# A change to a kernel

A Trainium2 kernel in raw Bass. Each change is traced through the code before it is run; then its result is given, and at the end why.

## The inputs

The reference program's inputs, by name, type and shape:

~~~text
x: float32 [64, 64, 1024]
itok_B_78_3631: int32 [64]
itok_B_0_7: int32 [64]
itok_B_2182_4065: int32 [64]
_lenS: int32 [64]
L0_cond_log_dt: float32 [64]
L0_cond_C: float32 [64, 64, 2]
L0_cond_log_A_real: float32 [64, 64]
L0_cond_A_imag: float32 [64, 64]
L0_cond_D: float32 [64]
L1_cond_W_sess: float32 [8, 64, 128]
L1_cond_b_sess: float32 [8, 128]
L1_cond_W2: float32 [128, 64]
L1_cond_b2: float32 [64]
~~~

## The kernel

This version passes the check below. Parts that the changes do not touch are left out, as marked.

~~~python
import math
from contextlib import ExitStack
import concourse.bass as bass
from concourse import mybir
# ... lines 5 to 10 stand in the diff
N = 64
HID, SESS = 128, 8
P = 128
CH = T // P
# ... lines 15 to 28 stand in the diff
    eng.wait_ge(sem, value)
def build_program(nc, x, len1, sid, len2, chans, log_dt, cc, log_a, a_imag, dskip, w_sess, b_sess, w2, b2, out):
    kr = nc.dram_tensor("kr", (C, KPAD), F32, kind="Internal").ap()
    x_rows = x.rearrange("b c t -> (b c) t")
    out_rows = out.rearrange("b c t -> (b c) t")
    toeplitz = bass.AP(kr.tensor, 0, [[KPAD, C], [1, P], [1, T]])
    ctx = ExitStack()
    early = ExitStack()
    late = ExitStack()
    with ctx:
        def sb(name, shape, dt=F32, where=ctx):
            return where.enter_context(nc.sbuf_tensor(name, shape, dt))
# ... lines 41 to 101 stand in the diff
        wbl = sb("wbl", [P, 2, 2, HID], F32R)
# ... lines 103 to 136 stand in the diff
        wh_done = sem("wh_done")
        wl_done = sem("wl_done")
        conv_done = sem("conv_done")
        y_done = sem("y_done")
        xn_loaded = [sem(f"xn_loaded{n}") for n in range(2)]
        ys_loaded = [sem(f"ys_loaded{n}") for n in range(2)]
        wg_loaded = [sem(f"wg_loaded{n}") for n in range(2)]
        wb_zero = sem("wb_zero")
        wbh_done = sem("wbh_done")
        wbl_done = sem("wbl_done")
        t2_done = sem("t2_done")
        xc_done = sem("xc_done")
        xch_done = sem("xch_done")
# ... lines 150 to 155 left out
        out_done = sem("out_done")
        stored = [sem(f"stored{n}") for n in range(2)]
        block = ctx.enter_context(nc.Block())
        STEPS = 2 * PAIRS
        def steps_of(eng, step):
            for k in (2, 3):
                step(-1, k)
            for k in range(4):
                step(0, k)
            with eng.Fori(1, STEPS // 4 - 1) as i:
                for k in range(4):
# ... lines 167 to 226 stand in the diff
                sp.dma_start(ys[:, m % 2, :, :].rearrange("p i n -> p (i n)"),
                             y[:, bass.ds(q, 1), :, :, :].rearrange("p q i b c -> p (q i b c)")
                             ).then_inc(ys_loaded[m % 2], 16)
                need(sp, xc_done, i * 4 + (2 * m - 2))
                sp.dma_start(xin[:, m % 2, :], x_rows[bass.ds(i * (2 * P) + m * P, P), :]
# ... lines 232 to 238 stand in the diff
                sp.wait_ge(out_done, i * 4 + (2 * m + 2))
                sp.dma_start(out_rows[bass.ds(i * (2 * P) + m * P, P), :], z[:, m % 2, :]
# ... lines 241 to 246 stand in the diff
                for m in range(2):
                    if not isinstance(i, int) or 2 * i + m + 2 < PAIRS:
                        load_pair(i, m + 2)
                    if not isinstance(i, int) or 2 * i + m > 0:
                        store_pair(i - (1 - m), 1 - m)
            moves2(0)
            with sp.Fori(1, PAIRS // 2 - 1) as i:
                moves2(i)
            moves2(PAIRS // 2 - 1)
            store_pair(PAIRS // 2 - 1, 1)
            for n in range(2):
                sp.wait_ge(stored[n], 16 * (PAIRS // 2))
        @block.gpsimd
        def _(pool):
            nc.gpsimd.memset(dplace[:], 0.0)
            nc.gpsimd.memset(zrow[:], 0.0).then_inc(d_zero, 1)
            nc.gpsimd.memset(ones[:], 1.0).then_inc(ident_done, 1)
            pool.wait_ge(ident_done, 1)
            nc.gpsimd.affine_select(out=ident[:], in_=ones[:], compare_op=ALU.is_equal, fill=0.0, base=0,
                                    pattern=[[-1, P]], channel_multiplier=1).then_inc(ident_done, 1)
            nc.gpsimd.iota(exps_i[:, 0, :], pattern=[[-1, RAD]], base=RAD - 1, channel_multiplier=0).then_inc(iota_done, 1)
            nc.gpsimd.iota(exps_i[:, 1, :], pattern=[[-RAD, RAD]], base=RAD * (RAD - 1),
                           channel_multiplier=0).then_inc(iota_done, 1)
            nc.gpsimd.iota(time_i[:], pattern=[[P, CH]], base=P - 1, channel_multiplier=-1).then_inc(iota_done, 1)
            nc.gpsimd.iota(row_i[:], pattern=[[1, T]], base=0, channel_multiplier=0).then_inc(iota_done, 1)
            for n in range(2):
                pool.wait_ge(iota_done, 4 + n)
                nc.gpsimd.iota(chan_i[n * C:(n + 1) * C, :], pattern=[[0, 1]], base=0,
# ... lines 275 to 280 stand in the diff
                pool.wait_ge(z_done, i * 4 + (k + 1))
                half = slice((k % 2) * HALF, (k % 2 + 1) * HALF)
                m = (k // 2) % 2
                nc.gpsimd.tensor_tensor(z[:, m, half], z[:, m, half], xc[:, m, half], ALU.add).then_inc(out_done, 1)
            for k in range(4):
                step(0, k)
            with pool.Fori(1, STEPS // 4 - 1) as i:
                for k in range(4):
                    step(i, k)
            for k in range(4):
# ... lines 291 to 333 stand in the diff
                need(act, mm1_done, i * 4 + (2 * m - 2))
                q = i * 2 + m
                for b in range(2):
                    part = slice(b * C, (b + 1) * C)
                    nc.scalar.activation(wbh[part, m % 2, b, :], wg[part, m % 2, :], ACT.Copy,
                                         scale=cmask[part, bass.ds(q, 1)]).then_inc(wbh_done, 1)
            act.wait_ge(wb_zero, 4)
            def step(i, k):
                if isinstance(i, int) and 4 * i + k == -2:
                    split_sess(0, 0)
                if exists(i, k) and k % 2 == 0 and exists(i, k + 2):
                    split_sess(i, k // 2 + 1)
                if exists(i, k + 2):
                    act.wait_ge(xc_done, i * 4 + (k + 3))
                    need(act, mm1_done, i * 4 + (k + 1))
                    m = ((k + 2) // 2) % 2
                    half = slice((k % 2) * HALF, (k % 2 + 1) * HALF)
                    nc.scalar.copy(xch[:, k % 2, :], xc[:, m, half]).then_inc(xch_done, 1)
                if exists(i, k + 1):
                    n = (k + 1) % 2
                    act.wait_ge(tables_done, 1)
                    act.wait_ge(mm1_done, i * 4 + (k + 2))
                    need(act, mm2_done, i * 4 + k)
                    for b in range(2):
                        col = i * 4 + (2 * ((k + 1) // 2) + b)
                        nc.scalar.activation(hid[:, n, b, :], ps_h[:, n, b, :], ACT.Gelu,
                                             bias=bias_t[:, bass.ds(col, 1)]).then_inc(hid_done, 1)
            steps_of(act, step)
        @block.vector
        def _(dve):
            steps = [0]
            def link(ins):
# ... lines 366 to 373 stand in the diff
                nc.vector.memset(phase[part, 1:2], v + 0.25)
# ... lines 375 to 384 stand in the diff
            link(TS(s[10], s[2], 0.5, 0.25, ALU.mult, ALU.add))
            TS(s[9], s[10], MAGIC, -MAGIC, ALU.add, ALU.add)
            link(TS(s[8], s[8], -MAGIC, None, ALU.add))
            STT(s[3], s[2], 0.5, s[8], ALU.mult, ALU.subtract)
            TT(s[4], s[10], s[9], ALU.subtract).then_inc(red_half, 1)
            TT(s[11], s[0], s[0], ALU.mult)
            link(TT(s[12], ai[:], ai[:], ALU.mult))
            link(TT(s[11], s[11], s[12], ALU.add))
            link(nc.vector.reciprocal(s[11], s[11]))
            dve.wait_ge(sin_half, 2)
            link(TS(s[12], s[5], -1.0, 1.0, ALU.mult, ALU.add))
            link(nc.vector.reciprocal(s[12], s[12]))
            STT(s[13], s[5], 2.0, s[12], ALU.mult, ALU.mult)
            STT(s[14], s[6], 2.0, s[6], ALU.mult, ALU.mult)
            link(STT(s[15], s[6], 2.0, s[7], ALU.mult, ALU.mult))
            TS(s[12], s[14], -1.0, 1.0, ALU.mult, ALU.add)
            link(STT(s[16], s[13], 1.0, s[15], ALU.add, ALU.mult))
            link(TT(s[12], s[13], s[12], ALU.mult))
            link(TT(s[12], s[12], s[14], ALU.subtract))
            TT(s[13], c_re, s[12], ALU.mult)
            TT(s[14], c_im, s[16], ALU.mult)
            TT(s[15], c_re, s[16], ALU.mult)
            link(TT(s[17], c_im, s[12], ALU.mult))
            TT(s[13], s[13], s[14], ALU.subtract)
            link(TT(s[15], s[15], s[17], ALU.add))
            TT(s[12], s[13], s[0], ALU.mult)
            TT(s[14], s[15], ai[:], ALU.mult)
            TT(s[16], s[13], ai[:], ALU.mult)
            link(TT(s[17], s[15], s[0], ALU.mult))
            TT(s[14], s[14], s[12], ALU.subtract)
            link(TT(s[16], s[16], s[17], ALU.add))
            for n in range(2):
                part = slice(n * N, (n + 1) * N)
                sign = 1.0 - 2.0 * n
                nc.vector.tensor_copy(stack[:, 0, part], s[2])
                nc.vector.tensor_copy(stack[:, 1, part], s[1])
                STT(stack[:, 2, part], s[14], 2.0 * sign, s[11], ALU.mult, ALU.mult)
                STT(stack[:, 3, part], s[16], -2.0 * sign, s[11], ALU.mult, ALU.mult).then_inc(stack_done, 1)
# ... lines 423 to 494 stand in the diff
                nc.vector.tensor_tensor(
# ... lines 496 to 518 stand in the diff
            def split_sess(i, m):
                dve.wait_ge(wbh_done, i * 4 + (2 * m + 2))
                q = i * 2 + m
                for b in range(2):
                    part = slice(b * C, (b + 1) * C)
                    last = nc.vector.scalar_tensor_tensor(
                        wbl[part, m % 2, b, :], wg[part, m % 2, :], cmask[part, bass.ds(q, 1)],
                        wbh[part, m % 2, b, :], ALU.mult, ALU.subtract)
                last.then_inc(wbl_done, 1)
            def step(i, k):
                hf = k % 2
                half = slice(hf * HALF, (hf + 1) * HALF)
                if exists(i, k + 2):
# ... lines 532 to 535 left out
                    need(dve, out_done, i * 4 + (k - 1))
                    nc.vector.tensor_tensor(
                        xc[:, m, half].rearrange("p (i t) -> p i t", t=P),
                        ps_t[:, hf, :].rearrange("p (i t) -> p i t", t=P)[:, :, ::-1],
                        xin[:, m, half].rearrange("p (i t) -> p i t", t=P), ALU.add).then_inc(xc_done, 1)
                if isinstance(i, int) and 4 * i + k == -2:
# ... lines 542 to 544 left out
                if exists(i, k):
                    need(dve, z_done, i * 4 + (k - 1))
                    q = i * 2 + k // 2
                    nc.vector.tensor_scalar(tmask[:, hf, :], row_t[:, half], len2_p[:, bass.ds(q, 1)], None,
                                            ALU.is_lt).then_inc(tmask_done, 1)
                if exists(i, k + 2):
                    m = ((k + 2) // 2) % 2
                    dve.wait_ge(xch_done, i * 4 + (k + 3))
                    nc.vector.tensor_tensor(xcl[:, hf, :], xc[:, m, half], xch[:, hf, :],
                                            ALU.subtract).then_inc(xcl_done, 1)
                if exists(i, k):
# ... lines 556 to 558 left out
                    if hf == 0:
                        need(dve, stored[m], i * 16 + 0)
                    nc.vector.scalar_tensor_tensor(z[:, m, half], ps_y[:, hf, :], b2_col[:], tmask[:, hf, :],
                                                   ALU.add, ALU.mult).then_inc(z_done, 1)
            dve.wait_ge(in_late, 64)
            steps_of(dve, step)
        @block.tensor
        def _(pe):
            def transpose_x(i, m):
                pe.wait_ge(x_loaded[m % 2], i * 32 + (32 * (m // 2) + 32))
                need(pe, xl_done, i * 2 + m)
                for j in range(CH):
# ... lines 571 to 591 stand in the diff
            def conv(i, k):
                n, h, xs = k % 2, k % 2, (k // 2) % 2
# ... lines 594 to 618 stand in the diff
                if exists(i, k + 2):
                    hf, m = k % 2, ((k + 2) // 2) % 2
                    if hf == 0:
                        pe.wait_ge(ys_loaded[m], i * 16 + (16 * ((k + 2) // 4) + 16))
                    need(pe, xc_done, i * 4 + (k + 1))
                    for j in range(4):
                        last = nc.tensor.transpose(ps_t[:, hf, j * P:(j + 1) * P], ys[:, m, 4 * hf + j, :], ident[:])
                    last.then_inc(t2_done, 1)
                if exists(i, k + 1):
                    hf, m = (k + 1) % 2, ((k + 1) // 2) % 2
                    pe.wait_ge(xcl_done, i * 4 + (k + 2))
                    pe.wait_ge(wbl_done, i * 2 + ((k + 1) // 2 + 1))
                    need(pe, hid_done, i * 8 + 2 * k)
                    for b in range(2):
                        for t, (w, v) in enumerate(((wbh, xch), (wbh, xcl), (wbl, xch))):
                            last = nc.tensor.matmul(ps_h[:, hf, b, :], w[:, m, b, :], v[:, hf, :],
                                                    start=(t == 0), stop=(t == 2))
                    last.then_inc(mm1_done, 1)
                if exists(i, k):
                    hf = k % 2
                    pe.wait_ge(hid_done, i * 8 + (2 * k + 2))
                    need(pe, z_done, i * 4 + (k - 1))
                    for b in range(2):
                        last = nc.tensor.matmul(ps_y[b * C:(b + 1) * C, hf, :], w2_s[:], hid[:, hf, b, :],
                                                start=True, stop=True)
                    last.then_inc(mm2_done, 1)
            steps_of(pe, step)
_INS = ["x", "itok_B_78_3631", "itok_B_0_7", "itok_B_2182_4065", "_lenS", "L0_cond_log_dt", "L0_cond_C",
        "L0_cond_log_A_real", "L0_cond_A_imag", "L0_cond_D", "L1_cond_W_sess", "L1_cond_b_sess", "L1_cond_W2",
        "L1_cond_b2"]
def kernel(**inputs):
# ... lines 650 to 656 stand in the diff
        arrays[f"in_{name}"] = a
        args.append(nc.dram_tensor(f"in_{name}", a.shape, mybir.dt.from_np(a.dtype), kind="ExternalInput").ap())
    args.append(nc.dram_tensor("out_0", (B, C, T), F32, kind="ExternalOutput").ap())
    x, len1, sid, len2, chans, log_dt, cc, log_a, a_imag, dskip, w_sess, b_sess, w2, b2, out = args
    build_program(nc, x, len1, sid, len2, chans, log_dt, cc, log_a, a_imag, dskip, w_sess, b_sess, w2, b2, out)
    r = run_bass_kernel_spmd(nc, [arrays], core_ids=[0])
    return r.results[0]["out_0"]
~~~

## The check

Each version is built for the chip and then run in the instruction-level simulator with its race detector on. The run must end, and the outputs must be finite and agree with the reference within bounds. A version can fail by a data race, a semaphore race, a deadlock, NaN or inf, wrong values, a read of memory that it has not written, or a refusal by the build. The simulator fills memory that was never written with NaN and refuses most reads of bytes that still belong to an earlier tile. The race detector takes semaphore waits and drains, with what follows from them, as order. Queue order serves between TensorE's matmuls and transposes, except in the row-tile case below; on another engine it does not order a compute instruction's write after an earlier compute instruction's read, whatever the distance. It also counts as data races, when nothing orders them, two engines on one PSUM bank and 32-partition quadrant, reads included; two matmuls from different row tiles of one tiling mode into one bank and quadrant; and two Pool instructions in which different Q7 cores both read or both write the same 16 partitions, the cores being counted from each operand's start partition. A wait on an engine's compute instruction covers its earlier compute instructions. Most reads of SBUF or PSUM bytes last written under another tensor's name are refused, padding included.

## Change 1, to the kernel above

~~~diff
--- before.py
+++ after.py
@@ -5,6 +5,7 @@
 F32 = mybir.dt.float32
 F32R = mybir.dt.float32r
 I32 = mybir.dt.int32
+F16 = mybir.dt.float16
 ALU = mybir.AluOpType
 ACT = mybir.ActivationFunctionType
 B, C, T = 64, 64, 1024
@@ -15,14 +16,18 @@
 PAIRS = C // 2
 HALF = T // 2
 RAD = 32
-LAG0 = 3
+FAR = 5
+NEAR0 = T - P * FAR
+WSLOTS = 4
 KPAD = T + P
 QUAD = 4
-GROUPS = 4
-GC = C // GROUPS
+BODIES = C // QUAD
+AHEAD = 2
 MAGIC = 1.5 * 2.0 ** 23
 TURN = 6.283185
 INV_TURN = 1.0 / (2.0 * math.pi)
+LN2_HI = 0.693359375
+LN2_LO = math.log(2.0) - LN2_HI
 def need(eng, sem, value):
     if isinstance(value, int) and value <= 0:
         return
@@ -41,61 +46,64 @@
         def sem(name):
             return ctx.enter_context(nc.semaphore(name))
         ident = sb("ident", [P, P])
-        ones = sb("ones", [P, P])
-        time_i = sb("time_i", [P, CH], I32)
-        time_rev = sb("time_rev", [P, CH])
         mask1 = sb("mask1", [P, CH, B])
-        row_i = sb("row_i", [P, T], I32)
-        row_t = sb("row_t", [P, T])
-        chan_i = sb("chan_i", [P, 1], I32)
-        chan_of = sb("chan_of", [P, 1])
-        ints = sb("ints", [P, 4, B], I32)
-        ints_f = sb("ints_f", [P, 4, B])
+        row_t = sb("row_t", [P, T], F16)
+        sids = sb("sids", [1, B], I32)
         len2_p = sb("len2_p", [P, PAIRS])
         cmask = sb("cmask", [P, PAIRS])
-        sess_i = sb("sess_i", [SESS, 1], I32)
-        sess_of = sb("sess_of", [SESS, 1])
-        onehot = sb("onehot", [SESS, B])
-        bs = sb("bs", [SESS, HID])
         bias_t = sb("bias_t", [P, B])
         w2_s = sb("w2_s", [HID, C])
         b2_col = sb("b2_col", [P, 1])
         xin = sb("xin", [P, 2, T])
+        ones = sb("ones", [P, P], where=early)
+        row_i = sb("row_i", [P, T], I32, where=early)
+        time_i = sb("time_i", [P, CH], I32, where=early)
+        time_rev = sb("time_rev", [P, CH], where=early)
+        chan_i = sb("chan_i", [P, 1], I32, where=early)
+        chan_of = sb("chan_of", [P, 1], where=early)
+        ints = sb("ints", [P, 4, B], I32, where=early)
+        ints_f = sb("ints_f", [P, 4, B], where=early)
+        sess_i = sb("sess_i", [SESS, 1], I32, where=early)
+        sess_of = sb("sess_of", [SESS, 1], where=early)
+        onehot = sb("onehot", [SESS, B], where=early)
+        bs = sb("bs", [SESS, HID], where=early)
         la = sb("la", [C, N], where=early)
         ai = sb("ai", [C, N], where=early)
         ccs = sb("ccs", [C, N, 2], where=early)
         ld = sb("ld", [C, 1], where=early)
+        power = sb("power", [C, 1], I32, where=early)
+        tiny = sb("tiny", [C, 4], where=early)
         dt_c = sb("dt_c", [C, 1], where=early)
-        small = sb("small", [C, 20, N], where=early)
+        small = sb("small", [C, 18, N], where=early)
         stack = sb("stack", [C, 4, P], where=early)
-        par = sb("par", [P, 4, C], where=early)
         exps_i = sb("exps_i", [P, 2, RAD], I32, where=early)
-        exps = sb("exps", [P, 2, RAD], where=early)
-        phase = sb("phase", [P, 4], where=early)
-        mag1 = sb("mag1", [P, C, RAD], where=early)
-        mag2 = sb("mag2", [P, C, RAD], where=early)
-        turns = sb("turns", [P, 2, GC, RAD], where=early)
-        nearest = sb("nearest", [P, 3, GC, RAD], where=early)
-        wave = sb("wave", [P, 3, GC, RAD], where=early)
-        e1 = sb("e1", [P, 2, GC, RAD], where=early)
-        e2 = sb("e2", [P, 2, GC, RAD], where=early)
-        dplace = sb("dplace", [P, C // QUAD, RAD], where=early)
-        krow = sb("krow", [P, GROUPS, GC // QUAD, RAD], where=early)
         zrow = sb("zrow", [C, P], where=early)
         early.close()
         y = sb("y", [P, PAIRS, CH, 2, C])
-        wf = sb("wf", [P, 2, T], where=late)
-        wh = sb("wh", [P, 2, T], F32R, where=late)
-        wl = sb("wl", [P, 2, T], F32R, where=late)
-        xh = sb("xh", [P, 2, 2, LAG0 + CH, B], F32R, where=late)
-        xl = sb("xl", [P, 2, 2, LAG0 + CH, B], F32R, where=late)
+        par = sb("par", [P, 4, C], where=late)
+        exps = sb("exps", [P, 2, RAD], where=late)
+        phase = sb("phase", [P, 4], where=late)
+        mag = sb("mag", [P, 2, C, RAD], where=late)
+        turns = sb("turns", [P, 2, QUAD, RAD], where=late)
+        nearest = sb("nearest", [P, 3, QUAD, RAD], where=late)
+        wave = sb("wave", [P, 3, QUAD, RAD], where=late)
+        e1 = sb("e1", [P, QUAD, RAD], where=late)
+        e2 = sb("e2", [P, QUAD, RAD], where=late)
+        dplace = sb("dplace", [P, BODIES, RAD], where=late)
+        krow = sb("krow", [P, RAD], where=late)
+        wf = sb("wf", [P, WSLOTS, T], where=late)
+        wh = sb("wh", [P, 2, T - NEAR0], F32R, where=late)
+        wl = sb("wl", [P, 2, T - NEAR0], F32R, where=late)
+        xh = sb("xh", [P, 2, 2, CH, B], F32R, where=late)
+        xl = sb("xl", [P, 2, 2, CH, B], F32R, where=late)
+        xf = sb("xf", [P, 2, 2, 1 + CH - FAR, B], where=late)
         late.close()
         ys = sb("ys", [P, 2, CH, P])
         xc = sb("xc", [P, 2, T])
         xch = sb("xch", [P, 2, HALF], F32R)
         xcl = sb("xcl", [P, 2, HALF], F32R)
         hid = sb("hid", [P, 2, 2, HALF])
-        tmask = sb("tmask", [P, 2, HALF])
+        tmask = sb("tmask", [P, 2, HALF], F16)
         z = sb("z", [P, 2, T])
         wg = sb("wg", [P, 2, HID])
         wbh = sb("wbh", [P, 2, 2, HID], F32R)
@@ -103,34 +111,41 @@
         ps_t = ctx.enter_context(nc.psum_tensor("ps_t", [P, 2, 512], F32))
         ps_y = ctx.enter_context(nc.psum_tensor("ps_y", [P, 2, 512], F32))
         ps_h = ctx.enter_context(nc.psum_tensor("ps_h", [P, 2, 2, 512], F32))
-        in_small = sem("in_small")
+        in_ld = sem("in_ld")
+        in_la = sem("in_la")
+        in_ai = sem("in_ai")
         in_ints = sem("in_ints")
+        in_sids = sem("in_sids")
         in_late = sem("in_late")
         in_d = sem("in_d")
         ident_done = sem("ident_done")
         iota_done = sem("iota_done")
         d_zero = sem("d_zero")
         chain = sem("chain")
-        dt_done = sem("dt_done")
+        abs_done = sem("abs_done")
         red_half = sem("red_half")
         sin_half = sem("sin_half")
         stack_done = sem("stack_done")
         par_t = sem("par_t")
+        par_done = sem("par_done")
         mag_arg = sem("mag_arg")
+        mag_rest = sem("mag_rest")
         mag_done = sem("mag_done")
+        maker = sem("maker")
         wave_arg = sem("wave_arg")
         wave_done = sem("wave_done")
+        sum_done = sem("sum_done")
         e_done = sem("e_done")
         k_done = sem("k_done")
         krow_done = sem("krow_done")
         k_pad = sem("k_pad")
-        k_stored = [sem(f"k_stored{g}") for g in range(GROUPS)]
+        k_stored = sem("k_stored")
         onehot_done = sem("onehot_done")
         bias_mm = sem("bias_mm")
         tables_done = sem("tables_done")
         x_zero = sem("x_zero")
         x_loaded = [sem(f"x_loaded{n}") for n in range(2)]
-        w_loaded = [sem(f"w_loaded{n}") for n in range(2)]
+        w_loaded = [sem(f"w_loaded{n}") for n in range(WSLOTS)]
         xt_done = sem("xt_done")
         xh_done = sem("xh_done")
         xl_done = sem("xl_done")
@@ -167,60 +182,69 @@
                     step(i, k)
             for k in range(4):
                 step(STEPS // 4 - 1, k)
+        def rounds_of(eng, body):
+            body(0)
+            with eng.Fori(1, BODIES - AHEAD) as i:
+                body(i)
+            for i in range(BODIES - AHEAD, BODIES):
+                body(i)
+        def makes(i):
+            return not isinstance(i, int) or i < BODIES - AHEAD
         def exists(i, k):
             return not isinstance(i, int) or 0 <= 4 * i + k < STEPS
         @block.sync
         def _(sp):
-            sp.dma_start(ld[:], log_dt.rearrange("(h a) -> h a", a=1)).then_inc(in_small, 16)
-            sp.dma_start(la[:], log_a).then_inc(in_small, 16)
-            sp.dma_start(ai[:], a_imag).then_inc(in_small, 16)
-            sp.dma_start(ccs[:], cc).then_inc(in_small, 16)
-            for n, v in enumerate((len1, len2, chans, sid)):
-                sp.dma_start(ints[:, n, :], bass.AP(v.tensor, 0, [[0, P], [1, B]])).then_inc(in_ints, 16)
+            sp.dma_start(ld[:], log_dt.rearrange("(h a) -> h a", a=1)).then_inc(in_ld, 16)
+            sp.dma_start(la[:], log_a).then_inc(in_la, 16)
             def load_x(i, m):
                 need(sp, xt_done, i * 2 + (m - 1))
                 for h in range(2):
                     src = x[:, bass.ds(i * 4 + (2 * m + h), 1), :].rearrange("b c t -> (b c) t")
                     sp.dma_start(xin[h * B:(h + 1) * B, m % 2, :], src).then_inc(x_loaded[m % 2], 16)
             def load_w(i, k):
-                need(sp, wl_done, i * 4 + (k - 1))
+                need(sp, conv_done, i * 4 + (k - WSLOTS + 1))
                 src = toeplitz[bass.ds(i * 4 + k, 1)].rearrange("h s c -> (h s) c")
-                sp.dma_start(wf[:, k % 2, :], src).then_inc(w_loaded[k % 2], 16)
+                sp.dma_start(wf[:, k % WSLOTS, :], src).then_inc(w_loaded[k % WSLOTS], 16)
+            def store_kernels(j):
+                sp.wait_ge(krow_done, j + 1)
+                dst = kr[bass.ds(j * QUAD, QUAD), 0:T].rearrange("h (a b) -> h a b", b=RAD)
+                for q in range(QUAD):
+                    sp.dma_start(dst[q], krow[RAD * q:RAD * (q + 1), :]).then_inc(k_stored, 16)
             load_x(0, 0)
+            for n, v in enumerate((len1, len2, chans, sid)):
+                sp.dma_start(ints[:, n, :], bass.AP(v.tensor, 0, [[0, P], [1, B]])).then_inc(in_ints, 16)
+            sp.dma_start(sids[:], sid.rearrange("(a b) -> a b", a=1)).then_inc(in_sids, 16)
             load_x(0, 1)
             sp.wait_ge(d_zero, 1)
             for q in range(QUAD):
                 sp.dma_start(dplace[RAD * q + RAD - 1:RAD * q + RAD, :, RAD - 1:RAD],
-                             bass.AP(dskip.tensor, q, [[C, 1], [QUAD, C // QUAD], [1, 1]]),
+                             bass.AP(dskip.tensor, q, [[C, 1], [QUAD, BODIES], [1, 1]]),
                              allow_slow_non_contiguous=True).then_inc(in_d, 16)
             sp.dma_start(kr[:, T:KPAD], zrow[:]).then_inc(k_pad, 16)
             sp.dma_start(bs[:], b_sess).then_inc(in_late, 16)
             sp.dma_start(w2_s[:], w2).then_inc(in_late, 16)
             for n in range(2):
                 sp.dma_start(b2_col[n * C:(n + 1) * C, :], b2.rearrange("(s a) -> s a", a=1)).then_inc(in_late, 16)
-            for g in range(GROUPS):
-                sp.wait_ge(krow_done, g + 1)
-                for q in range(QUAD):
-                    dst = bass.AP(kr.tensor, (GC * g + q) * KPAD, [[RAD, RAD], [QUAD * KPAD, GC // QUAD], [1, RAD]])
-                    sp.dma_start(dst, krow[RAD * q:RAD * (q + 1), g, :, :]).then_inc(k_stored[g], 16)
+            load_x(0, 2)
             sp.wait_ge(k_pad, 16)
-            sp.wait_ge(k_stored[0], 16 * QUAD)
-            load_w(0, 0)
-            load_w(0, 1)
-            for g in range(1, GROUPS):
-                sp.wait_ge(k_stored[g], 16 * QUAD)
-            def loads1(i):
-                for m in range(2):
-                    if not isinstance(i, int) or 4 * i + 2 * m + 2 < C:
-                        load_w(i, 2 * m + 2)
-                    if not isinstance(i, int) or 4 * i + 2 * m + 4 < C:
-                        load_x(i, m + 2)
-                    if not isinstance(i, int) or 4 * i + 2 * m + 3 < C:
-                        load_w(i, 2 * m + 3)
-            loads1(0)
-            with sp.Fori(1, C // 4 - 1) as i:
-                loads1(i)
-            loads1(C // 4 - 1)
+            store_kernels(0)
+            sp.wait_ge(k_stored, 16 * QUAD)
+            for k in range(WSLOTS):
+                load_w(0, k)
+            store_kernels(1)
+            def body1(i):
+                if makes(i) or i < BODIES - 1:
+                    sp.wait_ge(k_stored, i * (16 * QUAD) + 2 * 16 * QUAD)
+                    load_x(i, 3)
+                    load_w(i, 4)
+                    load_w(i, 5)
+                if makes(i):
+                    load_x(i, 4)
+                    store_kernels(i + AHEAD)
+                if makes(i) or i < BODIES - 1:
+                    load_w(i, 6)
+                    load_w(i, 7)
+            rounds_of(sp, body1)
             def load_pair(i, m):
                 need(sp, t2_done, i * 4 + (2 * m - 2))
                 q = i * 2 + m
@@ -232,7 +256,7 @@
                              ).then_inc(xn_loaded[m % 2], 16)
                 need(sp, wbl_done, i * 2 + (m - 1))
                 for b in range(2):
-                    s = sp.value_load(ints[0:1, 3, bass.ds(i * 4 + (2 * m + b), 1)], min_val=0, max_val=SESS - 1)
+                    s = sp.value_load(sids[0:1, bass.ds(i * 4 + (2 * m + b), 1)], min_val=0, max_val=SESS - 1)
                     sp.dma_start(wg[b * C:(b + 1) * C, m % 2, :],
                                  w_sess[bass.ds(s, 1)].rearrange("s c n -> (s c) n")).then_inc(wg_loaded[m % 2], 16)
             def store_pair(i, m):
@@ -241,6 +265,7 @@
                              ).then_inc(stored[m % 2], 16)
             sp.wait_ge(xt_done, PAIRS)
             sp.wait_ge(y_done, C)
+            sp.wait_ge(in_sids, 16)
             load_pair(0, 0)
             load_pair(0, 1)
             def moves2(i):
@@ -275,6 +300,12 @@
                                channel_multiplier=1).then_inc(iota_done, 1)
             pool.wait_ge(iota_done, 6)
             nc.gpsimd.iota(sess_i[:], pattern=[[0, 1]], base=0, channel_multiplier=1).then_inc(iota_done, 1)
+            pool.wait_ge(par_done, 1)
+            rest = slice(AHEAD * QUAD, C)
+            count = C - AHEAD * QUAD
+            nc.gpsimd.tensor_tensor(
+                mag[:, :, rest, :], par[:, 1, rest].unsqueeze(1).unsqueeze(3).to_broadcast([P, 2, count, RAD]),
+                exps[:].unsqueeze(2).to_broadcast([P, 2, count, RAD]), ALU.mult).then_inc(mag_rest, 1)
             def step(i, k):
                 if not exists(i, k):
                     return
@@ -291,43 +322,49 @@
                 step(STEPS // 4 - 1, k)
         @block.scalar
         def _(act):
-            act.wait_ge(in_small, 64)
-            nc.scalar.activation(dt_c[:], ld[:], ACT.Exp).then_inc(dt_done, 1)
-            nc.scalar.activation(small[:, 0, :], la[:], ACT.Exp).then_inc(dt_done, 1)
+            act.dma_start(ai[:], a_imag).then_inc(in_ai, 16)
+            act.dma_start(ccs[:], cc).then_inc(in_ai, 16)
+            act.wait_ge(in_la, 16)
+            nc.scalar.activation(small[:, 0, :], la[:], ACT.Exp).then_inc(abs_done, 1)
             act.wait_ge(red_half, 1)
             nc.scalar.activation(small[:, 5, :], small[:, 1, :], ACT.Tanh, scale=0.5).then_inc(sin_half, 1)
             nc.scalar.activation(small[:, 6:8, :], small[:, 3:5, :], ACT.Sin, scale=TURN).then_inc(sin_half, 1)
+            first = slice(0, AHEAD * QUAD)
             act.wait_ge(mag_arg, 1)
-            nc.scalar.activation(mag1[:], mag1[:], ACT.Exp).then_inc(mag_done, 1)
-            act.wait_ge(mag_arg, 2)
-            nc.scalar.activation(mag2[:], mag2[:], ACT.Exp).then_inc(mag_done, 1)
-            for g in range(GROUPS):
-                for n in range(3):
-                    act.wait_ge(wave_arg, 3 * g + n + 1)
-                    nc.scalar.activation(wave[:, n], wave[:, n], ACT.Sin, scale=-TURN,
-                                         bias=phase[:, 3:4] if n == 2 else phase[:, 2:3]).then_inc(wave_done, 1)
+            nc.scalar.activation(mag[:, :, first, :], mag[:, :, first, :], ACT.Exp).then_inc(mag_done, 1)
+            def waves(j):
+                act.wait_ge(wave_arg, j * 2 + 1)
+                nc.scalar.activation(wave[:, 0:2], wave[:, 0:2], ACT.Sin, scale=-TURN, bias=phase[:, 2:3]
+                                     ).then_inc(wave_done, 1)
+                act.wait_ge(wave_arg, j * 2 + 2)
+                nc.scalar.activation(wave[:, 2], wave[:, 2], ACT.Sin, scale=-TURN, bias=phase[:, 3:4]
+                                     ).then_inc(wave_done, 1)
+            waves(0)
+            waves(1)
+            rest = slice(AHEAD * QUAD, C)
+            act.wait_ge(mag_rest, 1)
+            nc.scalar.activation(mag[:, :, rest, :], mag[:, :, rest, :], ACT.Exp).then_inc(mag_done, 1)
             def split_x(i, m):
                 act.wait_ge(xt_done, i * 2 + (m + 1))
                 need(act, conv_done, i * 4 + (2 * m - 2))
-                nc.scalar.copy(xh[:, m % 2, :, LAG0:, :],
-                               ps_t[:].rearrange("p n f -> p (n f)").rearrange("p (j h b) -> p h j b", h=2, b=B)
-                               ).then_inc(xh_done, 1)
+                xt = ps_t[:].rearrange("p n f -> p (n f)").rearrange("p (j h b) -> p h j b", h=2, b=B)
+                nc.scalar.copy(xf[:, m % 2, :, 1:, :], xt[:, :, 0:CH - FAR, :])
+                nc.scalar.copy(xh[:, m % 2], xt).then_inc(xh_done, 1)
             def split_w(i, k):
-                act.wait_ge(w_loaded[k % 2], i * 32 + (16 * (k // 2) + 16))
+                act.wait_ge(w_loaded[k % WSLOTS], i * 16 + (16 * (k // WSLOTS) + 16))
                 need(act, conv_done, i * 4 + (k - 1))
-                nc.scalar.copy(wh[:, k % 2, :], wf[:, k % 2, :]).then_inc(wh_done, 1)
+                nc.scalar.copy(wh[:, k % 2, :], wf[:, k % WSLOTS, NEAR0:]).then_inc(wh_done, 1)
             split_x(0, 0)
             split_w(0, 0)
             def body1(i):
                 for m in range(2):
                     split_w(i, 2 * m + 1)
-                    if not isinstance(i, int) or 2 * i + m + 1 < PAIRS:
+                    if makes(i) or 2 * i + m + 1 < PAIRS:
                         split_x(i, m + 1)
+                        if m == 0 and makes(i):
+                            waves(i + AHEAD)
                         split_w(i, 2 * m + 2)
-            body1(0)
-            with act.Fori(1, C // 4 - 1) as i:
-                body1(i)
-            body1(C // 4 - 1)
+            rounds_of(act, body1)
             def split_sess(i, m):
                 act.wait_ge(tables_done, 1)
                 act.wait_ge(wg_loaded[m % 2], i * 32 + (32 * (m // 2) + 32))
@@ -366,8 +403,7 @@
                 steps[0] += 1
                 ins.then_inc(chain, 1)
                 dve.wait_ge(chain, steps[0])
-            nc.vector.memset(xh[:, :, :, 0:LAG0, :].bitcast(F32), 0.0).then_inc(x_zero, 1)
-            nc.vector.memset(xl[:, :, :, 0:LAG0, :].bitcast(F32), 0.0).then_inc(x_zero, 1)
+            nc.vector.memset(xf[:, :, :, 0, :], 0.0).then_inc(x_zero, 1)
             for n, v in enumerate((0.25, 0.0)):
                 part = slice(n * N, (n + 1) * N)
                 nc.vector.memset(phase[part, 0:1], v)
@@ -375,10 +411,22 @@
                 nc.vector.memset(phase[part, 2:3], v * TURN)
                 last = nc.vector.memset(phase[part, 3:4], (v + 0.25) * TURN)
             link(last)
-            s = [small[:, n, :] for n in range(20)]
+            s = [small[:, n, :] for n in range(18)]
             c_re, c_im = ccs[:, :, 0], ccs[:, :, 1]
-            dve.wait_ge(dt_done, 2)
             TT, TS, STT = nc.vector.tensor_tensor, nc.vector.tensor_scalar, nc.vector.scalar_tensor_tensor
+            whole, rem, poly = tiny[:, 0:1], tiny[:, 1:2], tiny[:, 2:3]
+            dve.wait_ge(in_ld, 16)
+            link(TS(whole, ld[:], 1.0 / math.log(2.0), MAGIC, ALU.mult, ALU.add))
+            link(TS(whole, whole, -MAGIC, -126.0, ALU.add, ALU.max))
+            link(STT(rem, whole, -LN2_HI, ld[:], ALU.mult, ALU.add))
+            link(STT(rem, whole, -LN2_LO, rem, ALU.mult, ALU.add))
+            TS(power[:], whole, 127.0, 2.0 ** 23, ALU.add, ALU.mult)
+            link(TS(poly, rem, 1.0 / math.factorial(7), None, ALU.mult))
+            for n in range(6, 0, -1):
+                link(STT(poly, poly, 1.0 / math.factorial(n), rem, ALU.add, ALU.mult))
+            link(STT(dt_c[:], poly, 1.0, power[:].bitcast(F32), ALU.add, ALU.mult))
+            dve.wait_ge(in_ai, 32)
+            dve.wait_ge(abs_done, 1)
             TS(s[1], s[0], dt_c[:], -1.0, ALU.mult, ALU.mult)
             link(TS(s[2], ai[:], dt_c[:], INV_TURN, ALU.mult, ALU.mult))
             TS(s[8], s[2], 0.5, MAGIC, ALU.mult, ALU.add)
@@ -423,72 +471,75 @@
             dve.wait_ge(iota_done, 7)
             link(nc.vector.tensor_copy(exps[:], exps_i[:]))
             dve.wait_ge(par_t, 1)
-            link(nc.vector.tensor_copy(par[:], ps_h[:, 1, 0, 0:4 * C].rearrange("p (q h) -> p q h", q=4)))
-            def spread(q, hs):
-                return par[:, q, hs].unsqueeze(2).to_broadcast([P, hs.stop - hs.start, RAD])
-            def expo(n, count):
-                return exps[:, n, :].unsqueeze(1).to_broadcast([P, count, RAD])
-            every = slice(0, C)
-            TT(mag1[:], spread(1, every), expo(0, C), ALU.mult).then_inc(mag_arg, 1)
-            TT(mag2[:], spread(1, every), expo(1, C), ALU.mult).then_inc(mag_arg, 1)
-            for g in range(GROUPS):
-                hs = slice(GC * g, GC * (g + 1))
-                TT(turns[:, 0], spread(0, hs), expo(0, GC), ALU.mult)
-                link(TT(turns[:, 1], spread(0, hs), expo(1, GC), ALU.mult))
-                for n, (t, ph) in enumerate(((0, 0), (1, 0), (1, 1))):
-                    last = TS(nearest[:, n], turns[:, t], phase[:, ph:ph + 1], MAGIC, ALU.add, ALU.add)
-                link(last)
-                for n, t in enumerate((0, 1, 1)):
-                    STT(wave[:, n], nearest[:, n], MAGIC, turns[:, t], ALU.subtract, ALU.subtract
-                        ).then_inc(wave_arg, 1)
-                if g == 0:
-                    dve.wait_ge(mag_done, 2)
-                if g >= 2:
-                    dve.wait_ge(k_done, g - 1)
-                dve.wait_ge(wave_done, 3 * g + 1)
-                TT(e1[:, g % 2], wave[:, 0], mag1[:, hs], ALU.mult)
-                dve.wait_ge(wave_done, 3 * g + 3)
-                TT(wave[:, 1], wave[:, 1], spread(2, hs), ALU.mult)
-                link(TT(wave[:, 2], wave[:, 2], spread(3, hs), ALU.mult))
-                link(TT(wave[:, 1], wave[:, 1], wave[:, 2], ALU.add))
-                TT(e2[:, g % 2], wave[:, 1], mag2[:, hs], ALU.mult).then_inc(e_done, 1)
-                if g == 0:
-                    dve.wait_ge(in_ints, 64)
-                    nc.vector.tensor_copy(time_rev[:], time_i[:])
-                    nc.vector.tensor_copy(row_t[:], row_i[:])
-                    nc.vector.tensor_copy(chan_of[:], chan_i[:])
-                    nc.vector.tensor_copy(sess_of[:], sess_i[:])
-                    link(nc.vector.tensor_copy(ints_f[:], ints[:]))
-                    TT(mask1[:], time_rev[:].unsqueeze(2).to_broadcast([P, CH, B]),
-                       ints_f[:, 0, :].unsqueeze(1).to_broadcast([P, CH, B]), ALU.is_lt)
-                    TS(onehot[:], ints_f[0:SESS, 3, :], sess_of[:], None, ALU.is_equal).then_inc(onehot_done, 1)
-                    for n in range(2):
-                        part = slice(n * C, (n + 1) * C)
-                        own = ints_f[part].rearrange("p v (q b) -> p v q b", b=2)
-                        nc.vector.tensor_copy(len2_p[part, :], own[:, 1, :, n])
-                        last = TS(cmask[part, :], own[:, 2, :, n], chan_of[part, :], None, ALU.is_gt)
-                    link(last)
-                    dve.wait_ge(in_d, 64)
-                if g >= 1:
-                    finish_kernel = g - 1
-                    dve.wait_ge(k_done, g)
-                    TT(krow[:, finish_kernel], ps_h[:, 0, (g - 1) % 2, 0:P].rearrange("p (h b) -> p h b", b=RAD),
-                       dplace[:, GC // QUAD * (g - 1):GC // QUAD * g, :], ALU.add).then_inc(krow_done, 1)
-            g = GROUPS
-            dve.wait_ge(k_done, g)
-            TT(krow[:, g - 1], ps_h[:, 0, (g - 1) % 2, 0:P].rearrange("p (h b) -> p h b", b=RAD),
-               dplace[:, GC // QUAD * (g - 1):GC // QUAD * g, :], ALU.add).then_inc(krow_done, 1)
+            nc.vector.tensor_copy(par[:], ps_h[:, 1, 0, 0:4 * C].rearrange("p (q h) -> p q h", q=4)
+                                  ).then_inc(par_done, 1)
+            dve.wait_ge(par_done, 1)
+            first = AHEAD * QUAD
+            TT(mag[:, :, 0:first, :], par[:, 1, 0:first].unsqueeze(1).unsqueeze(3).to_broadcast([P, 2, first, RAD]),
+               exps[:].unsqueeze(2).to_broadcast([P, 2, first, RAD]), ALU.mult).then_inc(mag_arg, 1)
+            MAKER = 5
+            def angles(j):
+                own = par[:, 0, bass.ds(j * QUAD, QUAD)]
+                need(dve, e_done, j * 1)
+                TT(turns[:], own.unsqueeze(1).unsqueeze(3).to_broadcast([P, 2, QUAD, RAD]),
+                   exps[:].unsqueeze(2).to_broadcast([P, 2, QUAD, RAD]), ALU.mult).then_inc(maker, 1)
+                dve.wait_ge(maker, j * MAKER + 1)
+                TS(nearest[:, 0:2], turns[:], phase[:, 0:1], MAGIC, ALU.add, ALU.add).then_inc(maker, 1)
+                TS(nearest[:, 2], turns[:, 1], phase[:, 1:2], MAGIC, ALU.add, ALU.add).then_inc(maker, 1)
+                dve.wait_ge(maker, j * MAKER + 2)
+                STT(wave[:, 0:2], nearest[:, 0:2], MAGIC, turns[:], ALU.subtract, ALU.subtract).then_inc(wave_arg, 1)
+                dve.wait_ge(maker, j * MAKER + 3)
+                STT(wave[:, 2], nearest[:, 2], MAGIC, turns[:, 1], ALU.subtract, ALU.subtract).then_inc(wave_arg, 1)
+            def factors(j):
+                hs = bass.ds(j * QUAD, QUAD)
+                dve.wait_ge(wave_done, j * 2 + 2)
+                need(dve, k_done, j * 1)
+                for n in (1, 2):
+                    TT(wave[:, n], wave[:, n], par[:, n + 1, hs].unsqueeze(2).to_broadcast([P, QUAD, RAD]), ALU.mult
+                       ).then_inc(maker, 1)
+                TT(e1[:], wave[:, 0], mag[:, 0, hs, :], ALU.mult)
+                dve.wait_ge(maker, j * MAKER + 5)
+                TT(wave[:, 1], wave[:, 1], wave[:, 2], ALU.add).then_inc(sum_done, 1)
+                dve.wait_ge(sum_done, j + 1)
+                TT(e2[:], wave[:, 1], mag[:, 1, hs, :], ALU.mult).then_inc(e_done, 1)
+            def finish_kernels(j):
+                dve.wait_ge(k_done, j + 1)
+                need(dve, k_stored, j * (16 * QUAD))
+                TT(krow[:], ps_h[:, 0, 0, 0:RAD], dplace[:, bass.ds(j, 1), :].rearrange("p j b -> p (j b)"), ALU.add
+                   ).then_inc(krow_done, 1)
+            angles(0)
+            dve.wait_ge(mag_done, 1)
+            factors(0)
+            dve.wait_ge(in_d, 64)
+            angles(1)
+            finish_kernels(0)
+            factors(1)
+            finish_kernels(1)
+            dve.wait_ge(in_ints, 64)
+            nc.vector.tensor_copy(time_rev[:], time_i[:])
+            nc.vector.tensor_copy(row_t[:], row_i[:])
+            nc.vector.tensor_copy(chan_of[:], chan_i[:])
+            nc.vector.tensor_copy(sess_of[:], sess_i[:])
+            link(nc.vector.tensor_copy(ints_f[:], ints[:]))
+            TT(mask1[:], time_rev[:].unsqueeze(2).to_broadcast([P, CH, B]),
+               ints_f[:, 0, :].unsqueeze(1).to_broadcast([P, CH, B]), ALU.is_lt)
+            TS(onehot[:], ints_f[0:SESS, 3, :], sess_of[:], None, ALU.is_equal).then_inc(onehot_done, 1)
+            for n in range(2):
+                part = slice(n * C, (n + 1) * C)
+                own = ints_f[part].rearrange("p v (q b) -> p v q b", b=2)
+                nc.vector.tensor_copy(len2_p[part, :], own[:, 1, :, n])
+                last = TS(cmask[part, :], own[:, 2, :, n], chan_of[part, :], None, ALU.is_gt)
+            link(last)
             dve.wait_ge(bias_mm, 1)
             nc.vector.tensor_copy(bias_t[:], ps_h[:, 1, 1, 0:B]).then_inc(tables_done, 1)
             def split_x(i, m):
                 dve.wait_ge(xh_done, i * 2 + (m + 1))
                 nc.vector.tensor_tensor(
-                    xl[:, m % 2, :, LAG0:, :],
-                    ps_t[:].rearrange("p n f -> p (n f)").rearrange("p (j h b) -> p h j b", h=2, b=B),
-                    xh[:, m % 2, :, LAG0:, :], ALU.subtract).then_inc(xl_done, 1)
+                    xl[:, m % 2], ps_t[:].rearrange("p n f -> p (n f)").rearrange("p (j h b) -> p h j b", h=2, b=B),
+                    xh[:, m % 2], ALU.subtract).then_inc(xl_done, 1)
             def split_w(i, k):
                 dve.wait_ge(wh_done, i * 4 + (k + 1))
-                nc.vector.tensor_tensor(wl[:, k % 2, :], wf[:, k % 2, :], wh[:, k % 2, :],
+                nc.vector.tensor_tensor(wl[:, k % 2, :], wf[:, k % WSLOTS, NEAR0:], wh[:, k % 2, :],
                                         ALU.subtract).then_inc(wl_done, 1)
             def keep_y(i, k):
                 dve.wait_ge(conv_done, i * 4 + (k + 1))
@@ -496,23 +547,29 @@
                     y[:, :, :, :, bass.ds(i * 4 + k, 1)].rearrange("p q i b c -> p i q (b c)"),
                     ps_y[:, k % 2, :].rearrange("p (i q b) -> p i q b", i=CH, b=2),
                     mask1[:].rearrange("p i (q b) -> p i q b", b=2), ALU.mult).then_inc(y_done, 1)
-            for g in range(GROUPS):
-                dve.wait_ge(k_stored[g], 16 * QUAD)
-            dve.wait_ge(k_pad, 16)
             split_x(0, 0)
             split_w(0, 0)
+            dve.wait_ge(k_pad, 16)
             def body1(i):
                 for m in range(2):
+                    if not (isinstance(i, int) and i == 0 and m == 0):
+                        keep_y(i, 2 * m - 1)
                     split_w(i, 2 * m + 1)
+                    if m == 0 and makes(i):
+                        if isinstance(i, int) and i == 0:
+                            dve.wait_ge(mag_done, 2)
+                        angles(i + AHEAD)
+                    if makes(i) or 2 * i + m + 1 < PAIRS:
+                        split_x(i, m + 1)
+                    if m == 1 and makes(i):
+                        finish_kernels(i + AHEAD)
                     keep_y(i, 2 * m)
-                    if not isinstance(i, int) or 2 * i + m + 1 < PAIRS:
-                        split_x(i, m + 1)
+                    if m == 0 and makes(i):
+                        factors(i + AHEAD)
+                    if makes(i) or 2 * i + m + 1 < PAIRS:
                         split_w(i, 2 * m + 2)
-                    keep_y(i, 2 * m + 1)
-            body1(0)
-            with dve.Fori(1, C // 4 - 1) as i:
-                body1(i)
-            body1(C // 4 - 1)
+            rounds_of(dve, body1)
+            keep_y(BODIES - 1, 3)
             for t in (wbh, wbl):
                 for b in range(2):
                     nc.vector.memset(t[(1 - b) * C:(2 - b) * C, :, b, :].bitcast(F32), 0.0).then_inc(wb_zero, 1)
@@ -571,21 +628,21 @@
                     last = nc.tensor.transpose(ps_t[:, j // 4, (j % 4) * P:(j % 4 + 1) * P],
                                                xin[:, m % 2, j * P:(j + 1) * P], ident[:])
                 last.then_inc(xt_done, 1)
+            def kernels(j):
+                pe.wait_ge(e_done, j + 1)
+                need(pe, krow_done, j * 1)
+                for q in range(QUAD):
+                    last = nc.tensor.matmul(ps_h[RAD * q:RAD * (q + 1), 0, 0, 0:RAD], e2[:, q, :], e1[:, q, :],
+                                            start=True, stop=True)
+                last.then_inc(k_done, 1)
             pe.wait_ge(ident_done, 2)
             transpose_x(0, 0)
             pe.wait_ge(stack_done, 2)
             for q in range(4):
                 last = nc.tensor.transpose(ps_h[:, 1, 0, q * C:(q + 1) * C], stack[:, q, :], ident[0:C, 0:C])
             last.then_inc(par_t, 1)
-            for g in range(GROUPS):
-                pe.wait_ge(e_done, g + 1)
-                if g >= 2:
-                    pe.wait_ge(krow_done, g - 1)
-                for h in range(GC):
-                    q, col = h % QUAD, h // QUAD
-                    last = nc.tensor.matmul(ps_h[RAD * q:RAD * (q + 1), 0, g % 2, col * RAD:(col + 1) * RAD],
-                                            e2[:, g % 2, h, :], e1[:, g % 2, h, :], start=True, stop=True)
-                last.then_inc(k_done, 1)
+            kernels(0)
+            kernels(1)
             pe.wait_ge(onehot_done, 1)
             pe.wait_ge(in_late, 64)
             nc.tensor.matmul(ps_h[:, 1, 1, 0:B], bs[:], onehot[:], start=True, stop=True).then_inc(bias_mm, 1)
@@ -594,25 +651,26 @@
                 pe.wait_ge(wl_done, i * 4 + (k + 1))
                 pe.wait_ge(xl_done, i * 2 + (k // 2 + 1))
                 need(pe, y_done, i * 4 + (k - 1))
-                for d in range(CH):
-                    first = min(d, CH - 4)
-                    src = slice(LAG0 + first - d, LAG0 + CH - d)
-                    cols = slice(T - P * (d + 1), T - P * d)
+                for d in range(FAR):
+                    cols = slice(T - NEAR0 - P * (d + 1), T - NEAR0 - P * d)
                     for t, (w, v) in enumerate(((wh, xh), (wh, xl), (wl, xh))):
-                        last = nc.tensor.matmul(ps_y[:, n, first * B:], w[:, n, cols], v[:, xs, h, src, :],
-                                                start=(d == 0 and t == 0), stop=(d == CH - 1 and t == 2))
+                        nc.tensor.matmul(ps_y[:, n, d * B:], w[:, n, cols], v[:, xs, h, 0:CH - d, :],
+                                         start=(d == 0 and t == 0), stop=False)
+                for d in range(FAR, CH):
+                    first = min(d, CH - 2)
+                    last = nc.tensor.matmul(ps_y[:, n, first * B:], wf[:, k % WSLOTS, T - P * (d + 1):T - P * d],
+                                            xf[:, xs, h, 1 + first - d:1 + CH - d, :], start=False, stop=(d == CH - 1))
                 last.then_inc(conv_done, 1)
-            pe.wait_ge(x_zero, 2)
+            pe.wait_ge(x_zero, 1)
             def body1(i):
                 for m in range(2):
+                    if makes(i) or 2 * i + m + 1 < PAIRS:
+                        transpose_x(i, m + 1)
                     conv(i, 2 * m)
-                    if not isinstance(i, int) or 2 * i + m + 1 < PAIRS:
-                        transpose_x(i, m + 1)
                     conv(i, 2 * m + 1)
-            body1(0)
-            with pe.Fori(1, C // 4 - 1) as i:
-                body1(i)
-            body1(C // 4 - 1)
+                    if m == 0 and makes(i):
+                        kernels(i + AHEAD)
+            rounds_of(pe, body1)
             pe.wait_ge(xl_done, PAIRS)
             pe.wait_ge(y_done, C)
             def step(i, k):
@@ -650,7 +708,7 @@
     import numpy as np
     import concourse.bacc as bacc
     from concourse.bass_utils import run_bass_kernel_spmd
-    nc = bacc.Bacc("TRN2", target_bir_lowering=False, num_devices=1)
+    nc = bacc.Bacc("TRN2", target_bir_lowering=False, num_devices=1, dynamic_dma_scratch_size=8192)
     arrays, args = {}, []
     for name in _INS:
         a = np.ascontiguousarray(inputs[name])
~~~

### Trace

1. Hunks in order.
 - Constants: FAR=5, NEAR0=384, WSLOTS=4, BODIES=16, AHEAD=2.
 - Buffers: many setup tables move to `early` (under `y`). `mag`, `krow`, `wf` (4 slots), `wh`/`wl` (640 columns), `xh`/`xl` without lag padding, and new `xf` sit in `late`. `row_t` and `tmask` become F16; `sids` is new.
 - Semaphores: `in_ld`, `in_la`, `in_ai`, `in_sids`, `abs_done`, `par_done`, `mag_rest`, `maker`, `sum_done`; one `k_stored`; four `w_loaded`.
 - SP: kernel stores and weight loads run per four channels inside the loop.
 - Pool: a `mag` product.
 - ACT: `waves(j)`, `xf` copy, narrower `wh`.
 - DVE: dt by polynomial; `angles`, `factors`, `finish_kernels`; `keep_y` one step later.
 - PE: `kernels(j)`, mixed fp32r and fp32 convolution.
 - Host: `dynamic_dma_scratch_size=8192`.

2. Does SBUF fit? Permanent part: 512+2048+2048+256+128+128+256+256+4+8192 = 13828. `y`: 32*8*2*64*4 = 131072. `late`: 1024+256+16+16384+1024+1536+1536+512+512+2048+128+16384+5120+5120+8192+8192+4096 = 72080. The total is 216980, plus tens of bytes of rounding. The Trainium skill's SBUF page gives 224 KiB active less the descriptor scratch: 229376-8192 = 221184 with the scratch set here. About 4200 bytes remain. The second-phase group is only 48128, and `early` is near 16 KB, below `y`. It fits.

3. Are early tensors still in use when `y` overwrites them? The first `y` write is `keep_y(0,0)` on DVE.
 - `zrow`: DVE waits `k_pad`.
 - `bs`, `onehot`: DVE waits `bias_mm`.
 - `stack`: `par_t`.
 - Pool's `ones` and iotas: `iota_done` 7.
 - DVE's own reads: `link(last)` after `cmask`.
 - `la`: `abs_done`; `small`: `sin_half`.
 
 The one late reader, SP's session index, now reads `sids`, permanent and guarded by `in_sids` 16. Closed.

4. dt on DVE. `whole` rounds ld/ln2 with MAGIC; `rem` subtracts both parts of ln2. `power` is (whole+127)*2^23, exact in fp32 as a multiple of 2^23, so the int32 bits form 2^whole. The loop n=6..1 forms `(poly + 1/n!)*rem`, and the end adds 1 and scales. Each dependent instruction is linked; the unlinked `power` is covered by the next link. `in_ai` 32 counts both ACT DMAs and `abs_done` covers `small[:,0]`, replacing `dt_done`. Highest column used is s[17] of 18. Closed.

5. Does Pool's `mag` write collide? DVE writes channels 0..7, Pool 8..63, both halves. Pool waits `par_done`, a DVE instruction later than `exps`. ACT's second Exp waits `mag_rest`; DVE waits `mag_done` 2 in body 0 before group 2's factors. Broadcasts are [P,2,n,32], three free dimensions, as `keep_y` already uses. Pool touches SBUF only. Closed.

6. Kernel maker counts. Per j, `maker` rises 1 (turns), 2 (nearest), 2 (wave products) = MAKER 5. For j=0 the waits are 1, 2, 3, 5; for j=7: 36, 37, 38, 40. Calls alternate `angles`, `factors`, so the counts match. Rewriting `turns` and `wave` for j waits `e_done` j, covering the DVE reads of group j-1. `e1`, `e2` wait `k_done` j. ACT's waits 2j+1 and 2j+2 match the two `wave_arg` increments. Phases stay (0,0), (1,0), (1,1), with the bias column for n=2 kept.

7. PSUM for kernels: bank `ps_h[:,0,0]`, four 32-partition outputs, each `start=True` in its own quadrant, full K, hence column tiles. `kernels(j)` waits `krow_done` j, so DVE has read the bank. Channel 4j+q lands at partitions 32q; `dst[q]` stores row a, column b; `dplace` column j holds dskip[4j+q]. The layout agrees with the old one. `krow` rewrite waits `k_stored` 64j.

8. Can the merged `k_stored` mix increments? SP stores group 0, waits 64, stores group 1; body i waits 64i+128 before storing group i+2. One group of four is in flight and the waits are full totals. Body 14 waits 1024 = 16*64. Loads 4i+4..4i+7 read group i+1, complete by then. Closed.

9. `wf` reuse: channel k waits `conv_done` k-3, meaning channel k-4 is convolved; that follows its ACT and DVE reads through `wl_done`. Channel 7 waits 4. ACT's count for i=15, k=3 is 256, sixteen loads. `load_x` issues pairs 0..2, then 2i+3 and 2i+4, ending at 31 and 30; each waits the transpose of the pair two back.

10. Convolution indices. Near d=0 uses columns 512:640 of `wh`, original 896:1024; d=4 uses 0:128, original 384:512, and four chunks. Far d=5 uses `wf` 256:384 with `xf` 1:4 (192 columns); d=6 uses 1:3; d=7 uses 0:2 at columns 384:512, row 0 being the memset zero. Far operands are both fp32. One `start` over the whole bank comes first; later ones accumulate. `xf` is written before `xh_done` on ACT, so PE's `xl_done` covers it, and slot reuse waits `conv_done` 4i+2m-2. `x_zero` is now one increment, awaited as 1.

11. Is there a cycle between maker and convolution? Middle trip i=5.
 - DVE: keep_y(19), split_w(21), angles(7), split_x(11), keep_y(20), factors(7), split_w(22), keep_y(21), split_w(23), split_x(12), finish(7), keep_y(22), split_w(24).
 - ACT: split_w(21), split_x(11), waves(7), split_w(22), split_w(23), split_x(12), split_w(24).
 - PE: transpose 11, conv 20, conv 21, kernels(7), transpose 12, conv 22, conv 23.
 
 conv 21 needs `wl_done` 22 and `y_done` 20 (keep_y(19)); kernels(7) needs factors(7); finish(7) needs kernels(7) and store 6. Store 6 was issued in SP body 4 after finish(6). Weight 24 is loaded early in SP body 5 against `conv_done` 21. Weights 26, 27 follow store 7, hence finish(7), which needs neither. No cycle.

12. Ends. `makes` is false at 14 and 15; 2i+m+1 reaches 31 at i=15, m=0. `keep_y(i,-1)` reads bank 1 for channel 4i-1, and the trailing `keep_y(15,3)` gives `y_done` 64. At the start, kernels(1) needs finish(0), issued before factors(1); finish(1) needs store 0, which SP reaches after `xt_done` 1 and `k_pad`. Both end.

13. Second phase over late bytes: `ys`, `hid`, `wbh` overlay `mag`, `wf`, `wh`. SP waits `y_done` 64; DVE's memsets follow its wait on `conv_done` 64; ACT waits `wb_zero`. F16 holds 0..1023 and 0/1 exactly; VectorE computes in fp32, and `tmask` is an SBUF operand. Closed. A few second-phase lines are left out, and no change lands there.

14. No fault found. The riskiest new access is the far matmul reading `wf` directly while SP refills it; `need(sp, conv_done, i * 4 + (k - WSLOTS + 1))` closes it. The tight SBUF total is the main residual doubt. The forecast is a pass.

Verdict before the run: it passes the check (chance of passing: 83 in 100).

### Result

The version passed the check.

## Why change 1 passed

A near version failed with a data race:

~~~text
PsumBankConflict: PSUM bank conflict (core 0): DVE READ(ps_t) and the earlier Activation READ(ps_t) both use PSUM bank 0, partitions 0-31, and nothing orders them: the earlier instruction is Activation instruction #13 and engine DVE is only synchronized with Activation instructions through #12.
Prior Instruction I-614 : ACT TensorCopy out=[dt.float32@xf_set+64:[[1024, 128], [256, 2], [1, 192]]] in=[dt.float32@ps_t_set:[[1024, 128], [64, 2], [128, 3], [1, 64]]]  update:S[xf_done]++1
[cut]
~~~

From that version to this one:

~~~diff
--- before.py
+++ after.py
@@ -149,5 +149,4 @@
         xt_done = sem("xt_done")
         xh_done = sem("xh_done")
-        xf_done = sem("xf_done")
         xl_done = sem("xl_done")
         wh_done = sem("wh_done")
@@ -350,6 +349,6 @@
                 need(act, conv_done, i * 4 + (2 * m - 2))
                 xt = ps_t[:].rearrange("p n f -> p (n f)").rearrange("p (j h b) -> p h j b", h=2, b=B)
+                nc.scalar.copy(xf[:, m % 2, :, 1:, :], xt[:, :, 0:CH - FAR, :])
                 nc.scalar.copy(xh[:, m % 2], xt).then_inc(xh_done, 1)
-                nc.scalar.copy(xf[:, m % 2, :, 1:, :], xt[:, :, 0:CH - FAR, :]).then_inc(xf_done, 1)
             def split_w(i, k):
                 act.wait_ge(w_loaded[k % WSLOTS], i * 16 + (16 * (k // WSLOTS) + 16))
@@ -651,5 +650,4 @@
                 n, h, xs = k % 2, k % 2, (k // 2) % 2
                 pe.wait_ge(wl_done, i * 4 + (k + 1))
-                pe.wait_ge(xf_done, i * 2 + (k // 2 + 1))
                 pe.wait_ge(xl_done, i * 2 + (k // 2 + 1))
                 need(pe, y_done, i * 4 + (k - 1))
~~~

The place that could most easily break is the extra ScalarE read of `ps_t` for `xf`. VectorE reads the same PSUM for `xl` after only `dve.wait_ge(xh_done, i * 2 + (m + 1))`. The passing version issues `nc.scalar.copy(xf[:, m % 2, :, 1:, :], xt[:, :, 0:CH - FAR, :])` first and puts `.then_inc(xh_done, 1)` on the later `xh` copy. By the check's rule, a wait on an engine's compute instruction covers its earlier compute instructions, so that one wait orders both ACT reads before the DVE read.

The near version had the two copies the other way round, with the `xf` copy incrementing `xf_done`, which PE awaited and VectorE did not. The message names that very copy: I-614 writes `xf_set`, reads `ps_t_set`, updates `xf_done`, and is ACT instruction #13, while DVE is synchronized only through #12. Both read `ps_t` bank 0, partitions 0-31.

The deciding rule comes from the message and from the Trainium skill's PSUM page: two engines may not use one bank and quadrant at once, reads against reads included. The page reports the error and wrong read data for ScalarE with VectorE reads on trn2. Here likewise PE's next transposes wait `xl_done`, which follows both ACT reads.

The trace in hindsight. The forecast was right. Step 10 came closest to the decisive line: "`xf` is written before `xh_done` on ACT". It used that order only for PE's operand. No step checked the ACT and DVE reads of `ps_t` in one bank, which is the risk the near version met.

The recounted numbers hold. In step 2 the listed late terms add to 72080 and the total to 216980, which leaves 4204 bytes before rounding.

The pass settles the doubt about space named in step 14 for the build. Step 13 notes left-out second-phase lines; its verdict for that part rests on the printed ones.

To carry over. When a change adds a second ScalarE read of a PSUM tile that VectorE reads next, check that the semaphore VectorE awaits is incremented by the last of the ScalarE reads, since reads by two engines in one bank and quadrant collide too.
